# Moving the first layer norm's row normalisation from the Vector engine to GpSimd in the tail, and reordering the Vector engine's per-chunk steps

A Trainium2 kernel in raw Bass, reviewed for correctness before it was run.

## The reference

~~~python
import numpy as np
import jax
import jax.numpy as jnp
def _softmax(x, axis=-1):
    return jax.nn.softmax(x, axis=axis)
def _gelu(x):
    return jax.nn.gelu(x, approximate=True)
def _silu(x):
    return jax.nn.silu(x)
def _sigmoid(x):
    return jax.nn.sigmoid(x)
def _layernorm(x, axis=-1, eps=1e-05):
    m = jnp.mean(x, axis=axis, keepdims=True)
    v = jnp.var(x, axis=axis, keepdims=True)
    return (x - m) / jnp.sqrt(v + eps)
def _scatter_add(tgt, idx, src, axis=0):
    return tgt.at[idx].add(src)
def _segment_sum(src, seg, n):
    return jax.ops.segment_sum(src, seg, n)
kernel_name = 'mk_adj_resnorm_d2_adj_r2_2f964a'
def setup_inputs(seed: int=0):
    np.random.seed(seed)
    _w = jnp.asarray
    def _rec_inputs():
        import jax
        import jax.numpy as jnp
        _gk = jax.random.key(seed)
        x = -0.000929 + 1 * jax.random.normal(jax.random.fold_in(_gk, 1), (4096, 128), jnp.float32)
        _a = jax.random.bernoulli(jax.random.fold_in(_gk, 2), 0.00390625, (4096, 4096))
        _a = jnp.logical_or(_a, jnp.eye(4096, dtype=bool))
        _af = _a.astype(jnp.float32)
        _af = _af * jax.random.uniform(jax.random.fold_in(_gk, 3), (4096, 4096), jnp.float32, 0.05, 1)
        adj = _af
        return (x, adj)
    x, adj = _rec_inputs()
    def _L0_gnn_setup():
        import jax, jax.numpy as jnp
        import numpy as np
        N, H, HEADS = (2048, 128, 3)
        ALPHA = 0.2
        NEG_INF = -9000000000000000.0
        def _sign_adj(key, n, density):
            k1, k2 = jax.random.split(key)
            mask = jax.random.uniform(k1, (n, n)) < density
            sign = jnp.where(jax.random.uniform(k2, (n, n)) < 0.5, -1.0, 1.0)
            adj = jnp.where(mask, sign, 0.0).astype(jnp.float32)
            idx = jnp.arange(n)
            return adj.at[idx, idx].set(1.0)
        def _gru_cell(x, hstate, Wih, Whh, bih, bhh):
            gi = x @ Wih.T + bih
            gh = hstate @ Whh.T + bhh
            ir, iz, inn = jnp.split(gi, 3, axis=1)
            hr, hz, hn = jnp.split(gh, 3, axis=1)
            r = jax.nn.sigmoid(ir + hr)
            z = jax.nn.sigmoid(iz + hz)
            n = jnp.tanh(inn + r * hn)
            return (1.0 - z) * n + z * hstate
        def _gat_head(h, node_adj, edge_adj, W, a):
            hW = h @ W
            hp = (node_adj > 0).astype(hW.dtype) @ hW
            hm = (node_adj < 0).astype(hW.dtype) @ hW
            e_plus = jax.nn.leaky_relu(jnp.concatenate([hp, hm], axis=1) @ a, ALPHA)[:, 0]
            e_minus = jax.nn.leaky_relu(jnp.concatenate([hm, hp], axis=1) @ a, ALPHA)[:, 0]
            att = jnp.where(edge_adj > 0, e_plus[None, :], NEG_INF)
            att = jnp.where(edge_adj < 0, e_minus[None, :], att)
            att = jax.nn.softmax(att, axis=1)
            return att * edge_adj @ hW
        key = jax.random.key(seed)
        ks = jax.random.split(key, 16)
        std = 0.01
        gain = 1.414
        return {'h': jax.random.normal(ks[0], (N, H), jnp.float32), 'node_adj': _sign_adj(ks[1], N, 0.005), 'edge_adj': _sign_adj(ks[2], N, 0.005), 'gat_W': jax.random.normal(ks[3], (HEADS, H, H), jnp.float32) * (gain / np.sqrt(H, dtype=np.float32)), 'gat_a': jax.random.normal(ks[4], (HEADS, 2 * H, 1), jnp.float32) * 0.1, 'edge_Wih': jax.random.normal(ks[5], (3 * H, H), jnp.float32) * std, 'edge_Whh': jax.random.normal(ks[6], (3 * H, H), jnp.float32) * std, 'edge_bih': jnp.zeros((3 * H,), jnp.float32), 'edge_bhh': jnp.zeros((3 * H,), jnp.float32), 'node_Wih': jax.random.normal(ks[7], (3 * H, H), jnp.float32) * std, 'node_Whh': jax.random.normal(ks[8], (3 * H, H), jnp.float32) * std, 'node_bih': jnp.zeros((3 * H,), jnp.float32), 'node_bhh': jnp.zeros((3 * H,), jnp.float32)}
    _L0_gnn_all = _L0_gnn_setup()
    _L0_gnn_in = {k: v for k, v in _L0_gnn_all.items() if k in ('gat_W', 'gat_a', 'edge_Wih', 'edge_Whh', 'edge_bih', 'edge_bhh', 'node_Wih', 'node_Whh', 'node_bih', 'node_bhh')}
    del _L0_gnn_all
    def _L1_gnn_setup():
        import jax, jax.numpy as jnp
        import numpy as np
        N = 3072
        HID = 128
        T = 350
        DENSITY = 0.05
        key = jax.random.key(seed)
        k1, k2, k3, k4, k5, k6 = jax.random.split(key, 6)
        h = jax.random.normal(k1, (N, HID), dtype=jnp.float32)
        a = jax.random.uniform(k2, (N, N), dtype=jnp.float32)
        mask = jax.random.uniform(k3, (N, N)) < DENSITY
        adj = jnp.where(mask, a, 0.0)
        simlar = jax.random.normal(k4, (N, N), dtype=jnp.float32)
        s = 1.0 / np.sqrt(HID)
        W_proj = jax.random.uniform(k5, (HID, HID), minval=-s, maxval=s, dtype=jnp.float32)
        b_proj = jnp.zeros((HID,), dtype=jnp.float32)
        W_gcn = jax.random.uniform(k6, (HID, HID), minval=-s, maxval=s, dtype=jnp.float32)
        b_gcn = jnp.zeros((HID,), dtype=jnp.float32)
        return {'h': h, 'adj': adj, 'simlar': simlar, 'W_proj': W_proj, 'b_proj': b_proj, 'W_gcn': W_gcn, 'b_gcn': b_gcn}
    _L1_gnn_all = _L1_gnn_setup()
    _L1_gnn_in = {k: v for k, v in _L1_gnn_all.items() if k in ('W_proj', 'b_proj', 'W_gcn', 'b_gcn')}
    del _L1_gnn_all
    return {'x': x, 'adj': adj, 'L0_gnn_gat_W': _L0_gnn_in['gat_W'], 'L0_gnn_gat_a': _L0_gnn_in['gat_a'], 'L0_gnn_edge_Wih': _L0_gnn_in['edge_Wih'], 'L0_gnn_edge_Whh': _L0_gnn_in['edge_Whh'], 'L0_gnn_edge_bih': _L0_gnn_in['edge_bih'], 'L0_gnn_edge_bhh': _L0_gnn_in['edge_bhh'], 'L0_gnn_node_Wih': _L0_gnn_in['node_Wih'], 'L0_gnn_node_Whh': _L0_gnn_in['node_Whh'], 'L0_gnn_node_bih': _L0_gnn_in['node_bih'], 'L0_gnn_node_bhh': _L0_gnn_in['node_bhh'], 'L1_gnn_W_proj': _L1_gnn_in['W_proj'], 'L1_gnn_b_proj': _L1_gnn_in['b_proj'], 'L1_gnn_W_gcn': _L1_gnn_in['W_gcn'], 'L1_gnn_b_gcn': _L1_gnn_in['b_gcn']}
def reference(x, adj, L0_gnn_gat_W, L0_gnn_gat_a, L0_gnn_edge_Wih, L0_gnn_edge_Whh, L0_gnn_edge_bih, L0_gnn_edge_bhh, L0_gnn_node_Wih, L0_gnn_node_Whh, L0_gnn_node_bih, L0_gnn_node_bhh, L1_gnn_W_proj, L1_gnn_b_proj, L1_gnn_W_gcn, L1_gnn_b_gcn):
    import jax
    import jax.numpy as jnp
    def _L0_gnn_ref(h, node_adj, edge_adj, gat_W, gat_a, edge_Wih, edge_Whh, edge_bih, edge_bhh, node_Wih, node_Whh, node_bih, node_bhh):
        import jax, jax.numpy as jnp
        import numpy as np
        N, H, HEADS = (2048, 128, 3)
        ALPHA = 0.2
        NEG_INF = -9000000000000000.0
        def _sign_adj(key, n, density):
            k1, k2 = jax.random.split(key)
            mask = jax.random.uniform(k1, (n, n)) < density
            sign = jnp.where(jax.random.uniform(k2, (n, n)) < 0.5, -1.0, 1.0)
            adj = jnp.where(mask, sign, 0.0).astype(jnp.float32)
            idx = jnp.arange(n)
            return adj.at[idx, idx].set(1.0)
        def _gru_cell(x, hstate, Wih, Whh, bih, bhh):
            gi = x @ Wih.T + bih
            gh = hstate @ Whh.T + bhh
            ir, iz, inn = jnp.split(gi, 3, axis=1)
            hr, hz, hn = jnp.split(gh, 3, axis=1)
            r = jax.nn.sigmoid(ir + hr)
            z = jax.nn.sigmoid(iz + hz)
            n = jnp.tanh(inn + r * hn)
            return (1.0 - z) * n + z * hstate
        def _gat_head(h, node_adj, edge_adj, W, a):
            hW = h @ W
            hp = (node_adj > 0).astype(hW.dtype) @ hW
            hm = (node_adj < 0).astype(hW.dtype) @ hW
            e_plus = jax.nn.leaky_relu(jnp.concatenate([hp, hm], axis=1) @ a, ALPHA)[:, 0]
            e_minus = jax.nn.leaky_relu(jnp.concatenate([hm, hp], axis=1) @ a, ALPHA)[:, 0]
            att = jnp.where(edge_adj > 0, e_plus[None, :], NEG_INF)
            att = jnp.where(edge_adj < 0, e_minus[None, :], att)
            att = jax.nn.softmax(att, axis=1)
            return att * edge_adj @ hW
        dn = jnp.diag(node_adj)
        de = jnp.diag(edge_adj)
        idx = jnp.arange(node_adj.shape[0])
        node_adj_norm = node_adj.at[idx, idx].add(-dn)
        edge_adj_norm = edge_adj.at[idx, idx].add(-de)
        node_support = node_adj_norm @ h
        edge_output = _gru_cell(node_support, h, edge_Wih, edge_Whh, edge_bih, edge_bhh)
        edge_support = _gat_head(h, node_adj_norm, edge_adj_norm, gat_W[0], gat_a[0])
        for i in range(1, HEADS):
            edge_support = edge_support + _gat_head(h, node_adj_norm, edge_adj_norm, gat_W[i], gat_a[i])
        edge_support = edge_support / HEADS
        node_output = _gru_cell(edge_support, h, node_Wih, node_Whh, node_bih, node_bhh)
        return de[:, None] * edge_output + dn[:, None] * node_output
    def _L1_gnn_ref(h, adj, simlar, W_proj, b_proj, W_gcn, b_gcn):
        import jax, jax.numpy as jnp
        import numpy as np
        N = 3072
        HID = 128
        T = 350
        DENSITY = 0.05
        sim = jnp.tanh(adj * simlar)
        filt = sim * (adj > 0).astype(sim.dtype)
        vals, idx = jax.lax.top_k(filt, T)
        nnz = jnp.sum(filt != 0, axis=1)
        keep = jnp.arange(T)[None, :] < nnz[:, None]
        rows = jnp.arange(filt.shape[0])[:, None]
        new_adj = jnp.zeros_like(filt).at[rows, idx].set(jnp.where(keep, vals, 0.0))
        h2 = jnp.tanh(h @ W_proj + b_proj)
        feat = jax.nn.relu(new_adj @ (h2 @ W_gcn) + b_gcn)
        return feat
    x = _layernorm(x + _L0_gnn_ref(x, adj, adj, L0_gnn_gat_W, L0_gnn_gat_a, L0_gnn_edge_Wih, L0_gnn_edge_Whh, L0_gnn_edge_bih, L0_gnn_edge_bhh, L0_gnn_node_Wih, L0_gnn_node_Whh, L0_gnn_node_bih, L0_gnn_node_bhh), axis=-1)
    x = _layernorm(x + _L1_gnn_ref(x, adj, adj, L1_gnn_W_proj, L1_gnn_b_proj, L1_gnn_W_gcn, L1_gnn_b_gcn), axis=-1)
    return x
_drawn_inputs = setup_inputs
def setup_inputs(seed=0):
    import zlib
    import numpy as np
    out = dict(_drawn_inputs(seed))
    spreads = {'L0_gnn_edge_bih': (0.0, 0.334),
     'L0_gnn_edge_bhh': (0.0, 0.583),
     'L0_gnn_node_bih': (0.0, 0.37),
     'L0_gnn_node_bhh': (0.0, 0.582),
     'L1_gnn_b_proj': (0.0, 0.1),
     'L1_gnn_b_gcn': (0.0, 0.1)}
    factors = {'L0_gnn_gat_W': 6.338,
     'L0_gnn_gat_a': 6.823,
     'L0_gnn_edge_Whh': 4.184,
     'L0_gnn_node_Wih': 6.334,
     'L0_gnn_node_Whh': 4.12}
    for name, (base, spread) in spreads.items():
        noise = np.random.default_rng([zlib.crc32(name.encode()), seed]).standard_normal(out[name].shape)
        drawn = base * np.exp(spread * noise) if base else spread * noise
        out[name] = jnp.asarray(drawn.astype(out[name].dtype))
    for name, factor in factors.items():
        out[name] = (out[name] * factor).astype(out[name].dtype)
    return out
~~~

## The kernel before

This version passed the check below.

Parts that the change does not touch are left out, as marked.

~~~python
import math
from contextlib import ExitStack
import concourse.bass as bass
from concourse import mybir
ALU = mybir.AluOpType
ACT = mybir.ActivationFunctionType
AX_X = mybir.AxisListType.X
F32 = mybir.dt.float32
F32R = mybir.dt.float32r
BF16 = mybir.dt.bfloat16
I32 = mybir.dt.int32
P = 128
N = 4096
H = 128
HEADS = 3
NB = N // P
CHUNK = 4
CW = CHUNK * P
NCHUNK = NB // CHUNK
GRP = 8
NGRP = NB // GRP
QUARTER = N // 4
PIECE = 4
PW = PIECE * CW
NPIECE = NB // PIECE
NPIECES = NCHUNK * NPIECE
RING = 5
ALPHA = 0.2
NEG_INF = -9000000000000000.0
TOPK = 350
EPS = 1e-5
NPART = 3
NUV = 2 * HEADS
NST = 1 + NPART * NUV
ROWS = 32
LEVELS = 10
SPAN = 151.0
TOP = 80.0
LINES = 3 * LEVELS + 2
UNITS = HEADS * NCHUNK
STRIPS = P // LINES
NGROUP = UNITS // STRIPS
SCORE_MAX = 65536.0
TINY = 1e-33
F8 = mybir.dt.float8e4
NE = 1 + HEADS
LOWEST = -3.0e38
KINDS = ("edge", "node")
SCRATCH = {
# ... lines 50 to 56 left out
class Mem:
    def __init__(self, nc, ctx, tag=""):
        self.nc, self.ctx, self.tag = nc, ctx, tag
    def sb(self, name, shape, dt=F32):
        return self.ctx.enter_context(self.nc.sbuf_tensor(self.tag + name, shape, dt))
    def ps(self, name, shape, dt=F32):
        return self.ctx.enter_context(self.nc.psum_tensor(self.tag + name, shape, dt))
FIRST = [(c, g) for g in range(2, NPIECE) for c in range(2)] + [(c, g) for c in range(2) for g in range(2)]
X_WITH = [n for n, (c, g) in enumerate(FIRST) if c == 0]
# ... lines 66 to 89 left out
BY_TILE = 2
WARM = 7
UV_AFTER = 2 * NPIECE
MASKS_FIRST = UV_AFTER + 2
LAST_EARLY = 4
FLAG_STEPS = 10
# ... lines 96 to 115 left out
def support_phase(nc, sem, dram, keep):
# ... lines 117 to 127 left out
    with ExitStack() as ctx:
# ... lines 129 to 180 left out
        def gpsimd_program(pool):
            pool.wait_ge(const_ready, 80)
            for n in range(NPIECES):
# ... lines 184 to 187 left out
                for r in range(CHUNK):
                    one = pieces[:, n % RING, r, r * P:(r + 1) * P]
                    nc.gpsimd.tensor_tensor(one, one, off_diag[:, :], ALU.mult).then_inc(cleared, 1)
        def scalar_program(act):
            def count_below(n):
# ... lines 193 to 242 left out
        def vector_program(dve):
# ... lines 244 to 291 left out
            for k in range(NPART):
                nc.vector.tensor_copy(part[k], uv[:, :, :]).then_inc(split, 1)
                dve.wait_ge(split, 2 * k + 1)
                if k < NPART - 1:
                    nc.vector.tensor_tensor(uv[:, :, :], uv[:, :, :], part[k], ALU.subtract).then_inc(split, 1)
                    dve.wait_ge(split, 2 * k + 2)
            for n in range(MASKS_FIRST, NPIECES):
# ... lines 299 to 338 left out
            nc.vector.memset(back_col[:, :], MARGIN - TOP).then_inc(small, 1)
            nc.vector.tensor_tensor(dist[:, :, :], top, e, ALU.subtract).then_inc(small, 1)
            dve.wait_ge(small, 7)
            nc.vector.tensor_scalar(lev[:, :, :], dist[:, :, :], 1.0 / SPAN, -0.5, ALU.mult, ALU.add).then_inc(small, 1)
# ... lines 343 to 350 left out
            dve.wait_ge(small, 12)
            nc.vector.tensor_tensor(dist[:, :, :], e, ref[:, :, :], ALU.subtract).then_inc(small, 1)
            halves = [slice(0, NB // 2), slice(NB // 2, NB)]
            cut(halves[0])
            cut(halves[1])
            dve.wait_ge(exps, 1)
            for s in range(NPART):
                nc.vector.tensor_copy(value_parts[:, s, :, :], value[:, :, :]).then_inc(small, 1)
                dve.wait_ge(small, 14 + 2 * s)
                if s < NPART - 1:
                    nc.vector.tensor_tensor(value[:, :, :], value[:, :, :], value_parts[:, s, :, :], ALU.subtract).then_inc(small, 1)
                    dve.wait_ge(small, 15 + 2 * s)
            dve.wait_ge(totals, 1)
# ... lines 364 to 497 left out
def signed_scores_phase(nc, sem, dram, keep):
# ... lines 499 to 504 left out
    with ExitStack() as ctx:
# ... lines 506 to 534 left out
        def _(pool):
            with pool.Fori(0, NCHUNK // 2) as i:
                for b in range(2):
                    pool.wait_ge(loaded[b], 16 * CHUNK * (i + 1))
                    for r in range(CHUNK):
                        diag = a_t[b][:, r, bass.ds(((2 * i + b) * CHUNK + r) * P, P)]
                        nc.gpsimd.tensor_tensor(diag, diag, off_diag[:, :], ALU.mult).then_inc(cleared, 1)
        @block.vector
        def _(dve):
# ... lines 544 to 600 left out
UNIT = 2
NUNIT = NB // UNIT
SLOTS = 3
LEAD = 3
S_SLOTS = LEAD + 1
COLS = 8
# ... lines 607 to 613 left out
def signed_attention_phase(nc, sem, dram, keep):
# ... lines 615 to 626 left out
    with ExitStack() as ctx:
# ... lines 628 to 647 left out
        def _(sp):
# ... lines 649 to 662 left out
            sp.wait_ge(keep["small_loaded"], 16 * 5)
        @block.gpsimd
        def _(pool):
            per_tile = 8
            pool.wait_ge(diag_made, 1)
            with pool.Fori(0, NB // sets) as i:
                for b in range(sets):
                    t = sets * i + b
                    pool.wait_ge(bias_made, per_tile * (t + 1))
                    for buf in (bias[b], bias_neg):
                        diag = buf[:, bass.ds(t * P, P)]
                        nc.gpsimd.tensor_tensor(diag, diag, diag_bias[:, :], ALU.add).then_inc(bias_ready, 1)
        @block.scalar
        def _(act):
# ... lines 677 to 805 left out
def load_small(nc, engine, dram, keep, diagonal=True):
    with nc.allow_non_contiguous_dma(reason="biases and the diagonal"):
        for j, k in enumerate(KINDS):
            for s, w in enumerate(("_bih", "_bhh")):
# ... lines 810 to 815 left out
STEPS = 13
LOG_STEP, LOG_ZERO = math.log(2.0) / (1 << 23), -127.0 * math.log(2.0) + 0.03
MARGIN = 1.0
ROUND = 12582912.0
T_SLOTS = 6
AHEAD = 3
A_RING = 5
EARLY = 5
AT_FIRST = 2
SUMS_SLOT = 1
SHIFT_AT = (0, 22528)
PIECES_AT = SHIFT_AT[0] + 2 * HEADS * CW
TERMS_AT = PIECES_AT + A_RING * PW
Y_AT = SHIFT_AT[1] + 2 * HEADS * CW
ES_AT = NCHUNK * N - N
G_RING = 11
G_AT = (G_RING + 1) * PW
X1T_AT = G_RING * PW
H2T_AT = X1T_AT + 2 * CW
NEWTON = 3
ROOT_STEPS = 3 + 3 * NEWTON
ROOT_SEED = 1597463007.0
POOL_STEPS = 3 + 4 * NEWTON
ROOT_ON_ACT = NCHUNK - 1
READY = 3
W_SLOT, IN_SLOT = 3, 4
BUFFERS = ("edge_hid_n", "edge_r", "edge_z", "edge_n", "change", "both", "node_hid_n", "node_r",
           "node_z", "node_n", "mix")
BUFFER_SLOTS = (1, 2, 0)
END_PARTS = [(c, 0, CHUNK) for c in range(NCHUNK - 1)] + [(NCHUNK - 1, 0, CHUNK - 1), (NCHUNK - 1, CHUNK - 1, CHUNK)]
BIAS_FIRST = (len(END_PARTS) - 1,)
WEIGHT_LOADS = 8
CENTER_AT = (5, 10)
CENTER_KEPT_AT = (5, 20)
SCALED_BY_DVE = (NCHUNK - 2, NCHUNK - 1)
READS = ("z", "hid_n", "r")
def tail_programs(nc, sem, dram, keep, banks, m):
# ... lines 853 to 856 left out
    bias_step, mix_step, y_step, biased, cells, turned, rows_copied, stats_made, averaged, rooted = (
        sem("h_" + n) for n in ("bias_step", "mix_step", "y_step", "biased", "cells", "turned", "rows_copied", "stats_made", "averaged", "rooted"))
    x_done, projected, scaled, copied, centered, center_out = (
        sem("h_" + n) for n in ("x_done", "projected", "scaled", "copied", "centered", "center_out"))
    diag_loaded = [sem("h_diag_loaded0"), sem("h_diag_loaded1")]
    squared_a, filtered, products = sem("h_squared_a"), sem("h_filtered"), sem("h_products")
# ... lines 863 to 865 left out
    var_made, end_root = sem("h_var_made"), sem("h_end_root")
    ring, flat, ident, es, x1 = (keep[k] for k in ("ring", "flat", "ident", "es", "x_sb"))
    slots = ring[:, :, :, :].rearrange("p s k n -> p s (k n)")
    words = slots[:, W_SLOT, :]
# ... lines 870 to 883 left out
    g_all = flat[:, G_AT:G_AT + N].rearrange("p (t f) -> p t f", f=H)
    var, var2, root, root2, newton, newton2 = (m.sb("h_" + k, [P, NB]) for k in ("var", "var2", "root", "root2", "newton", "newton2"))
    stats, stats2 = (m.sb("h_" + k, [P, NB, 6]) for k in ("stats", "stats2"))
    moments, moments2 = (m.sb("h_" + k, [P, NB, 2]) for k in ("moments", "moments2"))
    bias_cols = m.sb("h_bias", [P, len(KINDS), 4])
    gate_bias = {k: {"rz": bias_cols[:, j, 0:2], "r": bias_cols[:, j, 0:1], "z": bias_cols[:, j, 1:2],
# ... lines 890 to 893 left out
    out_rows = dram["out"].rearrange("(t p) f -> p t f", p=P)
    def rows(c):
        return slice(c * CHUNK, (c + 1) * CHUNK)
    def part_rows(i):
# ... lines 898 to 922 left out
        nc.vector.scalar_tensor_tensor(piece(u), piece(u), 0.0, piece(u), ALU.max, ALU.mult).then_inc(squared_a, 1)
    def tanh(act, u):
        act.wait_ge(squared_a, u + 1)
        nc.scalar.activation(piece(u), piece(u), ACT.Tanh).then_inc(filtered, 1)
    def make_biases(dve):
        for j, k in enumerate(KINDS):
            rz, b_in, b_hid = gate_bias[k]["rz"], keep["biases"][:, j, 0, :], keep["biases"][:, j, 1, :]
            nc.vector.tensor_tensor(rz, b_in[:, 0:2], b_hid[:, 0:2], ALU.add).then_inc(bias_step, 1)
            dve.wait_ge(bias_step, 4 * j + 1)
            nc.vector.tensor_scalar(rz, rz, 0.5, None, ALU.mult).then_inc(bias_step, 1)
            nc.vector.tensor_copy(gate_bias[k]["in_n"], b_in[:, 2:3]).then_inc(bias_step, 1)
            nc.vector.tensor_copy(gate_bias[k]["hid_n"], b_hid[:, 2:3]).then_inc(bias_step, 1)
        nc.vector.memset(one_row[:, :], 1.0).then_inc(bias_step, 1)
        nc.vector.tensor_scalar(center, ident[:, :], 1.0 / H, None, ALU.subtract).then_inc(bias_step, 1)
    def center_weights(pe, bank):
        pe.wait_ge(w_loaded, 16 * WEIGHT_LOADS)
        pe.wait_ge(bias_step, 10)
        nc.tensor.matmul(bank[:, 0:H], center, w_proj, start=True, stop=True).then_inc(centered, 1)
    def keep_center(act, bank):
        act.wait_ge(centered, 1)
        nc.scalar.copy(w_center, bank[:, 0:H]).then_inc(center_out, 1)
    def pool_tail(pool):
        for c in range(NCHUNK):
            at, spread, (t, v, out) = POOL_STEPS * c, moments[:, rows(c), 1], (a[:, rows(c)] for a in (newton, var, root))
            pool.wait_ge(averaged, CHUNK * (c + 1))
            nc.gpsimd.tensor_scalar(t, spread, 1.0, EPS, ALU.mult, ALU.add).then_inc(rooted, 1)
            nc.gpsimd.tensor_scalar(v, spread, -0.5, -0.5 * EPS, ALU.mult, ALU.add).then_inc(rooted, 1)
            pool.wait_ge(rooted, at + 2)
            nc.gpsimd.tensor_scalar(out.bitcast(I32), t.bitcast(I32), -0.5, ROOT_SEED, ALU.mult, ALU.add).then_inc(rooted, 1)
            for j in range(NEWTON):
                pool.wait_ge(rooted, at + 4 * j + 3)
                nc.gpsimd.tensor_tensor(t, out, out, ALU.mult).then_inc(rooted, 1)
                pool.wait_ge(rooted, at + 4 * j + 4)
                nc.gpsimd.tensor_tensor(t, t, v, ALU.mult).then_inc(rooted, 1)
                pool.wait_ge(rooted, at + 4 * j + 5)
                nc.gpsimd.tensor_scalar(t, t, 1.5, None, ALU.add).then_inc(rooted, 1)
                pool.wait_ge(rooted, at + 4 * j + 6)
                nc.gpsimd.tensor_tensor(out, out, t, ALU.mult).then_inc(rooted, 1)
            if c not in SCALED_BY_DVE:
                pool.wait_ge(scaled, CHUNK * (c + 1))
                h = pre_h[c % 2].rearrange("p (r f) -> p r f", f=H)
                nc.gpsimd.tensor_tensor(h, h, b_proj.unsqueeze(1).broadcast_to([P, CHUNK, H]), ALU.add).then_inc(biased, 1)
    def sync_tail(sp):
        for c in range(2, NCHUNK):
            sp.wait_ge(gates_read["node"], 3 * (c - 1))
            sp.wait_ge(mix_step, 3 * (c - 1))
            load_in(sp, c)
            sp.wait_ge(cells, c - 1)
            load_diag(sp, c)
            load_unit(sp, READY + c - 2)
        for u in range(READY + NCHUNK - 2, G_RING):
            load_unit(sp, u)
        for u in range(G_RING, NPIECES):
            sp.wait_ge(products, u - G_RING + 1)
            load_unit(sp, u)
        for i in range(len(END_PARTS)):
            sp.wait_ge(finished, part_rows(i).stop)
            sp.dma_start(out_rows[:, part_rows(i), :], x1[:, part_rows(i), :]).then_inc(stored, 16)
    def scalar_tail(act, es_take_out, es_out):
        def read_z(k, c):
            if c:
                act.wait_ge(mix_step, 3 * c - 2)
                act.wait_ge(cell_step[k], c)
            act.wait_ge(gates_made[k], 4 * c + 1)
            nc.scalar.activation(z[k], gate_ps["z"][:, :], ACT.Tanh, bias=gate_bias[k]["z"], scale=0.5).then_inc(gates_read[k], 1)
        def read_hid(k, c):
            act.wait_ge(gates_made[k], 4 * c + 2)
            nc.scalar.activation(hid_n[k], gate_ps["hid_n"][:, :], ACT.Identity, bias=gate_bias[k]["hid_n"]).then_inc(gates_read[k], 1)
        def read_r(k, c):
            act.wait_ge(gates_made[k], 4 * c + 3)
            nc.scalar.activation(r[k], gate_ps["r"][:, :], ACT.Tanh, bias=gate_bias[k]["r"], scale=0.5).then_inc(gates_read[k], 1)
        def make_n(k, c):
            act.wait_ge(pre_step[k], 2 * (c + 1))
            if k == "node" and c:
                act.wait_ge(y_step, 2 * c - 1)
            nc.scalar.activation(n[k], hid_n[k], ACT.Tanh, bias=gate_bias[k]["in_n"]).then_inc(n_made[k], 1)
        def scale_h(c):
            act.wait_ge(rooted, POOL_STEPS * (c + 1))
            act.wait_ge(projected, c + 1)
            if c >= 2:
                act.wait_ge(copied, c - 1)
            for q in range(CHUNK):
                t = CHUNK * c + q
                nc.scalar.activation(pre_h[c % 2][:, q * P:(q + 1) * P], h_ps[c % 2][:, q * P:(q + 1) * P], ACT.Identity,
                                     scale=root[:, t:t + 1]).then_inc(scaled, 1)
        def copy_rows(c):
            act.wait_ge(turned, c + 1)
            nc.scalar.copy(x1[:, rows(c), :].rearrange("p r f -> p (r f)"), cell_ps[c % 2][:, :]).then_inc(rows_copied, 1)
        def make_h2(c):
            if c in SCALED_BY_DVE:
                act.wait_ge(scaled, CHUNK * (c + 1))
            else:
                act.wait_ge(biased, c + 1)
            nc.scalar.activation(g_all[:, rows(c), :].rearrange("p r f -> p (r f)"), pre_h[c % 2], ACT.Tanh).then_inc(copied, 1)
        def take_out(i):
            c, q, end = END_PARTS[i]
# ... lines 1019 to 1025 left out
        for c in range(NCHUNK):
# ... lines 1027 to 1035 left out
            make_n("edge", c)
            read_z("node", c)
            if c:
                copy_rows(c - 1)
            read_hid("node", c)
            if c >= 2:
                scale_h(c - 2)
            read_r("node", c)
            make_n("node", c)
        end = NCHUNK - 1
        make_h2(end - 2)
# ... lines 1047 to 1063 left out
    def vector_tail(dve):
        def pre_n(k, c):
            dve.wait_ge(gates_read[k], 3 * (c + 1))
            nc.vector.scalar_tensor_tensor(hid_n[k], r[k], 1.0, hid_n[k], ALU.add, ALU.mult).then_inc(pre_step[k], 1)
# ... lines 1068 to 1070 left out
        def weigh_x(c):
            for k in KINDS:
                dve.wait_ge(gates_read[k], 3 * c + 1)
            if c:
                dve.wait_ge(cells, c)
            nc.vector.scalar_tensor_tensor(mix, z["edge"], 2.0, z["node"], ALU.add, ALU.add).then_inc(mix_step, 1)
            dve.wait_ge(mix_step, 3 * c + 1)
            dve.wait_ge(diag_loaded[c % 2], 16 * (c // 2 + 1))
            nc.vector.scalar_tensor_tensor(mix, mix, 0.5, diag_rows[c % 2], ALU.mult, ALU.mult).then_inc(mix_step, 1)
            dve.wait_ge(mix_step, 3 * c + 2)
            nc.vector.scalar_tensor_tensor(mix, mix, 1.0, x_t[c % 2], ALU.add, ALU.mult).then_inc(mix_step, 1)
        def weigh_n(k, c):
            dve.wait_ge(n_made[k], c + 1)
            if c and k == "edge":
                dve.wait_ge(cells, c)
            out = change if k == "edge" else n[k]
            nc.vector.scalar_tensor_tensor(out, z[k], 1.0, n[k], ALU.subtract, ALU.mult).then_inc(cell_step[k], 1)
        def make_y(c):
            for k in KINDS:
                dve.wait_ge(cell_step[k], c + 1)
            nc.vector.tensor_tensor(change, change, n["node"], ALU.add).then_inc(y_step, 1)
            dve.wait_ge(y_step, 2 * c + 1)
            nc.vector.scalar_tensor_tensor(change, change, 0.5, diag_rows[c % 2], ALU.mult, ALU.mult).then_inc(y_step, 1)
            dve.wait_ge(y_step, 2 * c + 2)
            dve.wait_ge(mix_step, 3 * (c + 1))
            if c:
                dve.wait_ge(turned, c)
                dve.wait_ge(projected, c)
            nc.vector.tensor_tensor(both, mix, change, ALU.subtract).then_inc(cells, 1)
        def scale_h(c):
            dve.wait_ge(rooted, POOL_STEPS * (c + 1))
            dve.wait_ge(projected, c + 1)
            if c >= 2:
                dve.wait_ge(copied, c - 1)
            for q in range(CHUNK):
                t = CHUNK * c + q
                nc.vector.scalar_tensor_tensor(pre_h[c % 2][:, q * P:(q + 1) * P], h_ps[c % 2][:, q * P:(q + 1) * P], root[:, t:t + 1], b_proj,
                                               ALU.mult, ALU.add).then_inc(scaled, 1)
        def measure(tiles, buf, out, sem_stats, sem_averaged):
            for t in range(tiles.start, tiles.stop):
                nc.vector.bn_stats(buf[:, t, :], x1[:, t, :]).then_inc(sem_stats, 1)
            for t in range(tiles.start, tiles.stop):
                dve.wait_ge(sem_stats, t + 1)
                nc.vector.bn_aggr(out[:, t, :], buf[:, t, :]).then_inc(sem_averaged, 1)
        def normalize(tiles, out, roots, sem_out):
            for t in range(tiles.start, tiles.stop):
                nc.vector.tensor_scalar(x1[:, t, :], x1[:, t, :], out[:, t, 0:1], roots[:, t:t + 1], ALU.subtract, ALU.mult).then_inc(sem_out, 1)
        def measure_y(c):
            dve.wait_ge(rows_copied, c + 1)
            measure(rows(c), stats, moments, stats_made, averaged)
        def finish_x(c):
            normalize(rows(c), moments, root, x_done)
        def add_x1(i):
            tiles, (c, q, end) = part_rows(i), END_PARTS[i]
            n, source = end - q, back_ps[i % 2][:, q * P:end * P].rearrange("p (r f) -> p r f", f=H)
            dve.wait_ge(fed, i + 1)
            dve.wait_ge(x_done, tiles.stop)
            if i not in BIAS_FIRST:
                out = with_bias[:, 0:n * H].rearrange("p (r f) -> p r f", f=H)
                nc.vector.tensor_tensor(out, source, b_gcn.unsqueeze(1).broadcast_to([P, n, H]), ALU.add).then_inc(y2_step, 1)
                dve.wait_ge(y2_step, i + 1)
                source = out
            nc.vector.scalar_tensor_tensor(x1[:, tiles, :], source, 0.0, x1[:, tiles, :], ALU.max, ALU.add).then_inc(y2_done, 1)
            dve.wait_ge(y2_done, i + 1)
            measure(tiles, stats2, moments2, stats_made2, averaged2)
        def finish_y(i):
            tiles = part_rows(i)
            dve.wait_ge(averaged2, tiles.stop)
            spread = moments2[:, tiles, 1]
            if i < ROOT_ON_ACT:
                t, v, out, at = newton2[:, tiles], var2[:, tiles], root2[:, tiles], ROOT_STEPS * i
                nc.vector.tensor_scalar(t, spread, 1.0, EPS, ALU.mult, ALU.add).then_inc(rooted2, 1)
                nc.vector.tensor_scalar(v, spread, -0.5, -0.5 * EPS, ALU.mult, ALU.add).then_inc(rooted2, 1)
                dve.wait_ge(rooted2, at + 2)
                nc.vector.tensor_scalar(out.bitcast(I32), t.bitcast(I32), -0.5, ROOT_SEED, ALU.mult, ALU.add).then_inc(rooted2, 1)
                for j in range(NEWTON):
                    dve.wait_ge(rooted2, at + 3 * j + 3)
                    nc.vector.tensor_tensor(t, out, out, ALU.mult).then_inc(rooted2, 1)
                    dve.wait_ge(rooted2, at + 3 * j + 4)
                    nc.vector.tensor_tensor(t, t, v, ALU.mult).then_inc(rooted2, 1)
                    dve.wait_ge(rooted2, at + 3 * j + 5)
                    nc.vector.scalar_tensor_tensor(out, t, 1.5, out, ALU.add, ALU.mult).then_inc(rooted2, 1)
                dve.wait_ge(rooted2, ROOT_STEPS * (i + 1))
            else:
                nc.vector.tensor_scalar(var2[:, tiles], spread, 1.0, EPS, ALU.mult, ALU.add).then_inc(var_made, 1)
                dve.wait_ge(end_root, 2 * (i - ROOT_ON_ACT) + 1)
                nc.vector.reciprocal(root2[:, tiles], root2[:, tiles]).then_inc(end_root, 1)
                dve.wait_ge(end_root, 2 * (i - ROOT_ON_ACT) + 2)
            normalize(tiles, moments2, root2, finished)
        for c in range(NCHUNK):
            if c == 0:
                square_a(dve, 1)
            pre_n("edge", c)
            if c == 0:
                square_a(dve, 2)
            weigh_n("edge", c)
            weigh_x(c)
            pre_n("node", c)
            if c:
                measure_y(c - 1)
            weigh_n("node", c)
            make_y(c)
        end = NCHUNK - 1
        square_a(dve, 3)
        scale_h(end - 1)
        square_a(dve, 4)
        measure_y(end)
        square_a(dve, 5)
        square_a(dve, 6)
        scale_h(end)
        square_a(dve, 7)
        for u in range(NPIECE, NPIECES):
            square_a(dve, u)
            c, g = divmod(u, NPIECE)
            if g == 3:
                finish_x(c - 1)
            if c == end and g == 6:
                finish_x(end)
            if c < end and g == 5:
                add_x1(c - 1)
            if c < end and g == 7:
                finish_y(c - 1)
        add_x1(end - 1)
        finish_y(end - 1)
        for i in range(NCHUNK - 1, len(END_PARTS)):
            add_x1(i)
            finish_y(i)
    def tensor_tail(pe, combine, es_out):
        def gate(k, g, c):
            other, before = ("node", c) if k == "edge" else ("edge", c + 1)
            if before:
                if g == "in_n":
                    pe.wait_ge(pre_step[other], 2 * before)
                else:
                    pe.wait_ge(gates_read[other], 3 * before - 2 + READS.index(g))
            at = {"r": 0, "z": H, "in_n": 2 * H, "hid_n": 2 * H}[g]
            if g != "in_n":
                mm = nc.tensor.matmul(gate_ps[g][:, :], whh[k][:, at:at + H], x_t[c % 2], start=True, stop=g == "hid_n")
            if g != "hid_n":
                mm = nc.tensor.matmul(gate_ps[g][:, :], wih[k][:, at:at + H], ns_t[c % 2] if k == "edge" else es[:, c * CW:(c + 1) * CW],
                                      start=g == "in_n", stop=True)
            mm.then_inc(gates_made[k], 1)
        def turn_cells(c):
            pe.wait_ge(cells, c + 1)
            if c >= 2:
                pe.wait_ge(rows_copied, c - 1)
            for q in range(CHUNK):
                mm = nc.tensor.transpose(cell_ps[c % 2][:, q * P:(q + 1) * P], both[:, q * P:(q + 1) * P], ident[:, :])
            mm.then_inc(turned, 1)
        def project(c):
            pe.wait_ge(cells, c + 1)
            if c >= 2:
                pe.wait_ge(scaled, CHUNK * (c - 1))
            for q in range(CHUNK):
                mm = nc.tensor.matmul(h_ps[c % 2][:, q * P:(q + 1) * P], both[:, q * P:(q + 1) * P], w_center, start=True, stop=True)
            mm.then_inc(projected, 1)
        def graph(u, i, q=0, end=CHUNK, tiles=range(PIECE)):
            c, g = divmod(u, NPIECE)
            if c == 0:
                pe.wait_ge(copied, g + 1)
            pe.wait_ge(filtered, u + 1)
            if g == 0 and c < len(f_ps):
                if GATES[c] == "in_n":
                    pe.wait_ge(pre_step["node"], 2 * NCHUNK)
                else:
                    pe.wait_ge(gates_read["node"], 3 * NCHUNK - 2 + READS.index(GATES[c]))
            if g == 0 and i >= len(f_ps):
                pe.wait_ge(taken_out, i - len(f_ps) + 1)
            for j in tiles:
# ... lines 1240 to 1249 left out
        def feed(i):
# ... lines 1251 to 1253 left out
            pe.wait_ge(taken_out, i + 1)
            if i >= 2 and i not in BIAS_FIRST:
                pe.wait_ge(y2_done, i - 1)
            for t in range(q, end):
# ... lines 1258 to 1261 left out
        for c in range(NCHUNK):
# ... lines 1263 to 1269 left out
            pe.wait_ge(es_out, c + 1)
            gate("node", "z", c)
            if c >= 1:
                turn_cells(c - 1)
            gate("node", "hid_n", c)
            if c == 1:
                pe.wait_ge(center_out, 1)
                pe.wait_ge(es_out, NCHUNK)
            if c >= 1:
                project(c - 1)
            gate("node", "r", c)
            gate("node", "in_n", c)
        end = NCHUNK - 1
        graph(0, 0)
# ... lines 1284 to 1286 left out
        for u in range(2, end * NPIECE):
            c, g = divmod(u, NPIECE)
            graph(u, c)
            if c and g == 2:
                feed(c - 1)
        last = len(END_PARTS) - 1
# ... lines 1293 to 1303 left out
def on_dve(k):
    return 1 if k in (2, 4) or (k >= 12 and k % 2 == 0) else 2
def middle_phase(nc, sem, dram, keep):
    sums_done, sums_out, turned, step, shift_exps, move_exps, gaps_made, shifts_made, shifts_turned, shifts_out = (
# ... lines 1308 to 1316 left out
    with ExitStack() as ctx:
# ... lines 1318 to 1357 left out
        def sync_program(sp):
# ... lines 1359 to 1372 left out
            for n in range(NPIECES):
# ... lines 1374 to 1380 left out
                sp.dma_start(piece(n), dram["adj_c"][c, :, g * PIECE:(g + 1) * PIECE, :]).then_inc(loaded[n % A_RING], 16)
                if g == 5 and c + 1 < NCHUNK:
                    if c:
                        sp.wait_ge(y_scaled, HEADS * c)
# ... lines 1385 to 1393 left out
            for u in range(READY):
                last = max((n for n in range(NPIECES) if piece_at(n) < (u + 1) * PW and u * PW < piece_at(n) + PW), default=-1)
                if last >= 0:
                    sp.wait_ge(terms, PIECE * (last + 1))
# ... lines 1398 to 1403 left out
        def gpsimd_program(pool):
            for c in range(NCHUNK):
                n = NPIECE * c + c
                pool.wait_ge(loaded[n % A_RING], 16 * (n // A_RING + 1))
                for r in range(CHUNK):
                    one = piece(n)[:, r, r * P:(r + 1) * P]
                    nc.gpsimd.tensor_tensor(one, one, off_diag[:, :], ALU.mult).then_inc(cleared, 1)
            pool_tail(pool)
        def scalar_program(act):
# ... lines 1413 to 1459 left out
            for n in range(NB * NCHUNK):
# ... lines 1461 to 1466 left out
                if c + AT_FIRST < NGROUP:
# ... lines 1468 to 1471 left out
                    if k == 30:
                        rows_out(c + AT_FIRST)
                if n // NB and n % NB == 12:
                    es_take_out(n // NB - 1)
                if (c, k) == CENTER_KEPT_AT:
                    keep_center(act, rows_ps)
            scalar_tail(act, es_take_out, es_out)
        def vector_program(dve):
            def chain_levels(c):
# ... lines 1481 to 1495 left out
                nc.vector.tensor_tensor(gaps[:, :, :, :], middle[:, heads_of(c), :].unsqueeze(1).broadcast_to([P, CHUNK, STRIPS, LEVELS]),
                                        mid_shift[:, :, :].unsqueeze(3).broadcast_to([P, CHUNK, STRIPS, LEVELS]), ALU.subtract
                                        ).then_inc(gaps_made, 1)
                dve.wait_ge(gaps_made, c + 1)
                nc.vector.tensor_scalar(gaps[:, :, :, :], gaps[:, :, :, :], 1.0, None, ALU.min).then_inc(step, 1)
            def chain_shift(c):
# ... lines 1502 to 1518 left out
                dve.wait_ge(shifts_made, 2 * c + 1)
                nc.vector.tensor_tensor(moved[:, :, :], mid_shift[:, :, :], shift, ALU.subtract).then_inc(step, 1)
            def chain_den(c):
                n, out = STEPS * c, shifts[c % 2]
# ... lines 1523 to 1537 left out
            def gap(n):
# ... lines 1539 to 1545 left out
                for h in range(on_dve(k)):
                    last = nc.vector.tensor_scalar(term(n)[:, h, :], shift_of(c)[:, 0, h, :], e_cols[:, k, 1 + h:2 + h], 0.0,
                                                   ALU.subtract, ALU.max)
                last.then_inc(gaps_dve, 1)
            def make_terms(n):
# ... lines 1551 to 1716 left out
GATES = ("hid_n", "r", "z", "in_n")
def gate_phase(nc, sem, dram, keep):
# ... lines 1719 to 1724 left out
    with ExitStack() as ctx:
# ... lines 1726 to 1824 left out
        def _(dve):
            def pre_n(k, c):
                dve.wait_ge(gates_read[k], 3 * (c + 1))
                nc.vector.scalar_tensor_tensor(pre[k][:, :], r[k][:, :], 1.0, hid_n[k][:, :], ALU.add, ALU.mult).then_inc(pre_step[k], 1)
# ... lines 1829 to 1832 left out
            def make_cell(k, c, b):
                out, step = cell[k][:, :], cell_step[k]
                dve.wait_ge(n_made[k], c + 1)
                nc.vector.tensor_tensor(out, x_t[b][:, :], n[k][:, :], ALU.subtract).then_inc(step, 1)
                dve.wait_ge(step, 3 * c + 1)
                nc.vector.scalar_tensor_tensor(out, z[k][:, :], 1.0, out, ALU.add, ALU.mult).then_inc(step, 1)
# ... lines 1839 to 1847 left out
            def center(c):
# ... lines 1849 to 1854 left out
                dve.wait_ge(centered, 3 * c + 2)
                nc.vector.tensor_tensor(y, y, mu.unsqueeze(2).broadcast_to([P, CHUNK, H]), ALU.subtract).then_inc(centered, 1)
            def stage(c, b, i, before, after, long_before):
                if before:
                    pre_n("node", c - 1)
                if before:
                    make_cell("node", c - 1, 1 - b)
                    dve.wait_ge(cell_step["node"], 3 * c)
                    dve.wait_ge(cell_step["edge"], 3 * c)
                    nc.vector.tensor_tensor(both[:, :], cell["edge"][:, :], cell["node"][:, :], ALU.add).then_inc(cells, 1)
                if after:
                    pre_n("edge", c)
# ... lines 1867 to 1887 left out
def norm_phase(nc, sem, dram, keep):
# ... lines 1889 to 1891 left out
    with ExitStack() as ctx:
# ... lines 1893 to 1910 left out
        def _(dve):
            dve.wait_ge(keep["squared"], NB + 1)
            inverse_roots(nc, dve, var[:, :], root[:, :], keep["square_sums"][:, :], var_made, rooted)
            def finish_x(c):
                rows = slice(c * CHUNK, (c + 1) * CHUNK)
                nc.vector.tensor_tensor(x1[:, rows, :], x1[:, rows, :], root[:, rows].unsqueeze(2).broadcast_to([P, CHUNK, H]),
                                        ALU.mult).then_inc(x_done, 1)
            finish_x(0)
            finish_x(1)
# ... lines 1920 to 1927 left out
        def _(act):
            act.wait_ge(var_made, 1)
            nc.scalar.activation(root[:, :], var[:, :], ACT.Sqrt).then_inc(rooted, 1)
            act.wait_ge(w_loaded, 48)
            for c in range(NCHUNK + 1):
# ... lines 1933 to 1940 left out
        def _(pe):
            def turn(c):
                pe.wait_ge(x_done, c + 1)
                if c >= 2:
                    pe.wait_ge(x_copied, c - 1)
# ... lines 1946 to 1957 left out
            for c in range(NCHUNK):
# ... lines 1959 to 1968 left out
                mm.then_inc(multiplied, 1)
def inverse_roots(nc, dve, var, root, square_sums, var_made, rooted, part=0):
    nc.vector.tensor_scalar(var, square_sums, 1.0 / H, EPS, ALU.mult, ALU.add).then_inc(var_made, 1)
    dve.wait_ge(rooted, 2 * part + 1)
    nc.vector.reciprocal(root, root).then_inc(rooted, 1)
    dve.wait_ge(rooted, 2 * part + 2)
def load_graph_group(engine, dram, a_t, loaded, source, c, g):
# ... lines 1976 to 1981 left out
def graph_phase(nc, sem, dram, keep, source):
# ... lines 1983 to 1990 left out
    with ExitStack() as ctx:
# ... lines 1992 to 2004 left out
        def _(sp):
# ... lines 2006 to 2014 left out
            for c in range(NCHUNK):
                rows = slice(c * CHUNK, (c + 1) * CHUNK)
                sp.wait_ge(finished, c + 1)
                sp.dma_start(dram["out"].rearrange("(t p) f -> p t f", p=P)[:, rows, :], y2[:, rows, :]).then_inc(stored, 16)
            sp.wait_ge(stored, 16 * NCHUNK)
        @block.gpsimd
# ... lines 2021 to 2025 left out
        def _(dve):
# ... lines 2027 to 2031 left out
            def add_x1(c, b):
# ... lines 2033 to 2041 left out
                dve.wait_ge(centered, 3 * c + 2)
                nc.vector.tensor_tensor(y, y, mu.unsqueeze(2).broadcast_to([P, CHUNK, H]), ALU.subtract).then_inc(centered, 1)
            def finish(part, first, end):
                tiles = slice(first * CHUNK, end * CHUNK)
# ... lines 2046 to 2063 left out
        def _(act):
# ... lines 2065 to 2078 left out
            def take_root(part, first, end):
                tiles = slice(first * CHUNK, end * CHUNK)
                act.wait_ge(var_made, part + 1)
                nc.scalar.activation(root[:, tiles], var[:, tiles], ACT.Sqrt).then_inc(rooted, 1)
            def stage(c, b, before_last):
                tanh(c, b, 0)
# ... lines 2085 to 2128 left out
def top_k_phase(nc, sem, dram, keep):
    PAD = -TOPK % 8
    ROUNDS = (TOPK + PAD) // 8
    W = PAD + N
# ... lines 2133 to 2193 left out
def build(nc, dram):
    with ExitStack() as top:
        sems, spare = {}, []
        def sem(name):
            if name not in sems:
                sems[name] = spare.pop() if spare else top.enter_context(nc.semaphore(name))
# ... lines 2200 to 2297 left out
def kernel(**inputs):
# ... lines 2299 to 2302 left out
    for name, a in {**host_layout(inputs), **host_constants()}.items():
        arrays["in_" + name] = a
        dram[name] = nc.dram_tensor("in_" + name, a.shape, mybir.dt.from_np(a.dtype), kind="ExternalInput").ap()
    for name, shape in SCRATCH.items():
        dram[name] = nc.dram_tensor("scratch_" + name, shape, F32, kind="Internal").ap()
    dram["out"] = nc.dram_tensor("out", (N, H), F32, kind="ExternalOutput").ap()
# ... lines 2309 to 2311 left out
~~~

## The change

The tail's Vector engine is busy squaring adjacency pieces and finishing the output. The in-place normalisation of `x1` after the first block therefore moves to GpSimd, which already computes the inverse roots and is idle afterwards. `pool_tail` normalises all 32 row tiles once the last chunk's roots are computed and raises `x_done` per tile, which `add_x1` still awaits. `measure_y(c - 1)` also moves ahead of `pre_n("node", c)`, so that the Vector engine takes statistics while ScalarE is still reading the node gates.

~~~diff
--- before.py
+++ after.py
@@ -961,8 +961,11 @@
             if c not in SCALED_BY_DVE:
                 pool.wait_ge(scaled, CHUNK * (c + 1))
                 h = pre_h[c % 2].rearrange("p (r f) -> p r f", f=H)
                 nc.gpsimd.tensor_tensor(h, h, b_proj.unsqueeze(1).broadcast_to([P, CHUNK, H]), ALU.add).then_inc(biased, 1)
+        for c in range(NCHUNK):
+            for t in range(c * CHUNK, (c + 1) * CHUNK):
+                nc.gpsimd.tensor_scalar(x1[:, t, :], x1[:, t, :], moments[:, t, 0:1], root[:, t:t + 1], ALU.subtract, ALU.mult).then_inc(x_done, 1)
     def sync_tail(sp):
         for c in range(2, NCHUNK):
             sp.wait_ge(gates_read["node"], 3 * (c - 1))
             sp.wait_ge(mix_step, 3 * (c - 1))
@@ -1117,10 +1120,8 @@
                 nc.vector.tensor_scalar(x1[:, t, :], x1[:, t, :], out[:, t, 0:1], roots[:, t:t + 1], ALU.subtract, ALU.mult).then_inc(sem_out, 1)
         def measure_y(c):
             dve.wait_ge(rows_copied, c + 1)
             measure(rows(c), stats, moments, stats_made, averaged)
-        def finish_x(c):
-            normalize(rows(c), moments, root, x_done)
         def add_x1(i):
             tiles, (c, q, end) = part_rows(i), END_PARTS[i]
             n, source = end - q, back_ps[i % 2][:, q * P:end * P].rearrange("p (r f) -> p r f", f=H)
             dve.wait_ge(fed, i + 1)
@@ -1164,11 +1165,11 @@
             if c == 0:
                 square_a(dve, 2)
             weigh_n("edge", c)
             weigh_x(c)
-            pre_n("node", c)
             if c:
                 measure_y(c - 1)
+            pre_n("node", c)
             weigh_n("node", c)
             make_y(c)
         end = NCHUNK - 1
         square_a(dve, 3)
@@ -1181,12 +1182,8 @@
         square_a(dve, 7)
         for u in range(NPIECE, NPIECES):
             square_a(dve, u)
             c, g = divmod(u, NPIECE)
-            if g == 3:
-                finish_x(c - 1)
-            if c == end and g == 6:
-                finish_x(end)
             if c < end and g == 5:
                 add_x1(c - 1)
             if c < end and g == 7:
                 finish_y(c - 1)
~~~

## The check

The check is the build for the chip, then a run in the instruction-level simulator with its race detector on. The run must end, and the outputs must be finite and agree with the reference within bounds. The ways it can end:

A. it passes
B. a data race: two accesses to the same memory (SBUF, PSUM or DRAM) that nothing orders, a PSUM bank conflict among them
C. a semaphore race: a wait that different increments can meet, or an increment or clear that is not ordered with a wait and can change what the wait sees
D. deadlock or hang: instructions wait on each other for ever, whether the build finds the cycle, the simulator stops, or the run times out
E. NaN or inf turns up in an output or on the way
F. wrong values: finite, but they differ from the reference by more than the check allows
G. a read of memory that was never written or still holds another tile's data, or an access out of bounds
H. the build refuses the kernel: no space, an operand or instruction that the hardware rules do not allow, or a check of the builder such as low-precision accumulation
I. the chip stops the program with an error

## The review, before the run

**Reordering in `vector_tail`.** `measure_y(c - 1)` waits `rows_copied >= c`. ScalarE issues `copy_rows(c - 1)` after `read_z("node", c)` and before `read_hid` and `read_r("node", c)`. `pre_n("node", c)` needs `gates_read["node"] >= 3(c + 1)`, so the row copy always came before it. `copy_rows(c - 1)` needs `turned >= c`. PE issues that turn after `gate("node", "z", c)`, which needs the edge z gate read of chunk c and, by the wait just before it, `es_out >= c + 1`. No cycle appears, and the buffers of the two steps are disjoint.

**`x_done` counts.** The old `finish_x` gave 8 × 4 = 32 increments. GpSimd now gives 32, in tile order, as the only producer. `add_x1` waits `x_done >= tiles.stop`, with stops 4, 8, ..., 28, 31, 32. The count is met and has one source.

**Deadlock.** GpSimd's last outside waits are `averaged >= 32` and `scaled >= 24`. `measure_y(end)` runs on the Vector engine before any `add_x1`, and ScalarE raises `scaled` for chunks 0 to 5. Neither depends on `x_done`.

**`x1`.** ScalarE writes it in `copy_rows`. The Vector engine reads it in `bn_stats` after `rows_copied`, and `bn_aggr` waits for `stats_made` before raising `averaged`. GpSimd passes `averaged >= 32` in the chunk 7 trip, ahead of every normalisation. Both the write and the earlier reads are therefore ordered. Later Vector writes wait for `x_done`.

**`moments`.** It is written by `bn_aggr` and covered by the same `averaged` wait. The second norm uses `moments2`.

**`root`, the place that deserves the least trust.** GpSimd writes it itself. The final Newton step of each chunk is `nc.gpsimd.tensor_tensor(out, out, t, ALU.mult).then_inc(rooted, 1)`. `POOL_STEPS` is 15, so chunk c is complete at `rooted == 15(c + 1)`. What orders the new reads of `root[:, t:t + 1]` after those writes differs by chunk:

- Chunks 0 to 5: GpSimd waits `scaled >= 4(c + 1)`. ScalarE's `scale_h` raises that only after `act.wait_ge(rooted, POOL_STEPS * (c + 1))`. Ordered.
- Chunk 6: it is in `SCALED_BY_DVE`, so GpSimd has no `scaled` wait. The chunk 7 trip waits `rooted >= 105 + 2`, which includes increment 105. Ordered.
- Chunk 7: it is also in `SCALED_BY_DVE`. The last wait on `rooted` is `at + 4 * j + 6` with `at = 105` and `j = 2`, that is 119. The final write of `root[:, 28:32]` raises 120, and GpSimd never waits for 120. The new loop has no wait at all.

Tiles 28 to 31 thus read as pointer scalars four columns whose last writer has no observed completion. The 28 earlier normalisations lie between them, but they wait for nothing. The old code was covered because `scale_h(end)` on the Vector engine waited `rooted >= 120` before any `finish_x`. That wait does not constrain GpSimd.

Program order does not appear to be enough. Every other dependent pair in `pool_tail` has an explicit wait on GpSimd's own `rooted`. On the Vector engine, `finish_y` waits `rooted2, ROOT_STEPS * (i + 1)` before `normalize`. The Trainium skill's GPSIMD Engine Reference says completion gates only those who wait on the semaphore and does not hold back the next Pool instruction. Each core reads only its own partitions here, so the value would probably be right on silicon and in simulation. A happens-before race detector would still see an unordered write and read of `root[:, 28:32]`. The likeliest rescue is a detector that accepts program order on one engine at that distance.

A `pool.wait_ge(rooted, POOL_STEPS * NCHUNK)` before the new loop would close it.

**Build and numerics.** All operands are fp32 in SBUF, and both pointer scalars are [P, 1] fp32. The operation and order match the old `normalize`. No new memory is allocated, and no PSUM operand reaches GpSimd.

Chances: A 0.19, B 0.72, C 0.02, D 0.02, E 0.01, F 0.01, G 0.01, H 0.02, I 0.00.

Forecast: B

## The result

The version failed with a data race.

~~~text
RaceCondition: Single-core race (core 0)
READ(h_root) without proper synchronization with prior op WRITE(h_root) which is Pool instruction #196, but this READ is only synchronized with Pool instructions through #195.
Prior Instruction I-2309 :  PL TensorTensor wait:S[h_rooted]>=119 out=[dt.float32@h_root_set+28:[[32, 128], [1, 4]]] in=[dt.float32@h_root_set+28:[[32, 128], [1, 4]], dt.float32@h_newton_set+28:[[32, 128], [1, 4]]] op=AluOpType.mult  update:S[h_rooted]++1
Current Instruction I-2338 :  PL TensorScalarPtr out=[dt.float32@x_sb_set+3584:[[4096, 128], [1, 128]]] in=[dt.float32@x_sb_set+3584:[[4096, 128], [1, 128]], dt.float32@h_moments_set+56:[[64, 128], [1, 1]], dt.float32@h_root_set+28:[[32, 128], [1, 1]]] op0=AluOpType.subtract reverse0=False op1=AluOpType.mult reverse1=False apply_transpose=False is_tensor_scalar_addr=False is_scalar_tensor_tensor=False is_tensor_tensor_scan=False negate_second_output=False  update:S[h_x_done]++1
~~~

## The repair

A later version passed the same check. Against the failing version:

~~~diff
--- before.py
+++ after.py
@@ -957,18 +957,19 @@
                 pool.wait_ge(rooted, at + 4 * j + 5)
                 nc.gpsimd.tensor_scalar(t, t, 1.5, None, ALU.add).then_inc(rooted, 1)
                 pool.wait_ge(rooted, at + 4 * j + 6)
                 nc.gpsimd.tensor_tensor(out, out, t, ALU.mult).then_inc(rooted, 1)
             if c not in SCALED_BY_DVE:
                 pool.wait_ge(scaled, CHUNK * (c + 1))
                 h = pre_h[c % 2].rearrange("p (r f) -> p r f", f=H)
                 nc.gpsimd.tensor_tensor(h, h, b_proj.unsqueeze(1).broadcast_to([P, CHUNK, H]), ALU.add).then_inc(biased, 1)
         for c in range(NCHUNK):
+            pool.wait_ge(rooted, POOL_STEPS * (c + 1))
             for t in range(c * CHUNK, (c + 1) * CHUNK):
                 nc.gpsimd.tensor_scalar(x1[:, t, :], x1[:, t, :], moments[:, t, 0:1], root[:, t:t + 1], ALU.subtract, ALU.mult).then_inc(x_done, 1)
     def sync_tail(sp):
         for c in range(2, NCHUNK):
             sp.wait_ge(gates_read["node"], 3 * (c - 1))
             sp.wait_ge(mix_step, 3 * (c - 1))
             load_in(sp, c)
             sp.wait_ge(cells, c - 1)
             load_diag(sp, c)
~~~

## Why

**The cause.** The new loop at the end of `pool_tail` reads `root[:, t:t + 1]` on GpSimd, and for the last four tiles nothing orders that read after the write.

`POOL_STEPS` is 3 + 4 × 3 = 15, and chunk 7 starts at `at` = 105. Its last wait is `pool.wait_ge(rooted, at + 4 * j + 6)` with `j` = 2, which is 119. After it comes `nc.gpsimd.tensor_tensor(out, out, t, ALU.mult).then_inc(rooted, 1)`. That instruction writes `root[:, 28:32]` and raises `rooted` to 120.

GpSimd never waits for 120. Chunk 7 is in `SCALED_BY_DVE`, so the `scaled` wait is skipped as well, and the new loop contained no wait.

**The message.** The prior instruction is a Pool TensorTensor multiply with `wait:S[h_rooted]>=119` and output `h_root_set+28`, four columns wide. That is the final Newton product of chunk 7.

The current instruction reads `x_sb_set+3584`, `h_moments_set+56` and `h_root_set+28`. Since 3584 = 28 × 128 and 56 = 28 × 2, it is the normalisation of tile 28, the first of chunk 7. The numbers I-2309 and I-2338 are 29 apart, which fits the 28 normalisations of tiles 0 to 27 in between.

The text "only synchronized with Pool instructions through #195" is the wait for 119. Increment 119 comes from `nc.gpsimd.tensor_scalar(t, t, 1.5, None, ALU.add)`, the instruction just before the write, #196. The detector therefore does not take program order on Pool as synchronisation, even across 28 instructions.

Tiles 0 to 27 were not reported. Pool alone raises `rooted`, so having seen 119 covers every root of chunks 0 to 6, the last of which is complete at 105.

**What the move lost.** In the old version the normalisation ran on the Vector engine. There `scale_h(end)` waits `dve.wait_ge(rooted, POOL_STEPS * (c + 1))`, which is 120, before the loop that called `finish_x`. That wait is still in the code, but it holds only the Vector engine.

**The repair.** The one added line is `pool.wait_ge(rooted, POOL_STEPS * (c + 1))` before each chunk's four normalisations. At `c` = 7 it waits for 120, which is met only when the final write has completed. This is a real ordering edge, so it cures the fault and does not merely silence the check.

It cannot hang, because the increments it awaits come from Pool instructions issued earlier. For `c` = 0 to 6 it asks for 15 to 105, already reached once 119 was seen. Those seven waits add no order.

**What has nothing to do with it.** The earlier `measure_y(c - 1)`, the removed `finish_x` calls, the per-tile `x_done` increments and the new GpSimd accesses to `x1` and `moments` all stay unchanged in the version that passed.

**Not settled.** The log shows one race. By the code, tiles 29 to 31 read the other three columns of the same unordered write, but no report for them is shown. A single wait for 120 ahead of the loop should be enough (not run). Whether the failing version computed right values was not shown.

## On a chip

Harm on a chip is possible but not shown. The Trainium skill's GPSIMD Engine Reference says a Pool instruction's completion holds back only what waits on its semaphore, and reports stale reads when another core wrote the partitions. Here each core would read its own partitions, 28 instructions after the write. The page does not say whether that case is safe.

## The review in hindsight

The review named the fault, the columns and a repair of the same kind, one wait for 120 ahead of the loop. The step that decided it was to ask, for each chunk, which wait on GpSimd itself follows the last write of `root`. It worked this out as "that is 119" against a final increment of 120, and added "GpSimd never waits for 120." The message shows the wait for 119 and the write after it that nothing on Pool awaits.

It also saw why the old code was safe: the wait for 120 sat on the Vector engine and did not move with the work.

It left one question open, whether the detector would accept program order on one engine at that distance. It leaned the right way from the code, since every other dependent pair in `pool_tail` waits on `rooted`.

There was no flaw that mattered. The route through ScalarE's `scaled` for chunks 0 to 5 was longer than needed: the wait for 119 on Pool's own semaphore already covers chunks 0 to 6.

## What to carry to other kernels

When work moves to another engine, list the waits that protected its inputs on the old engine and find each one again on the new engine. If the new engine is itself the producer, check that it waits for its own last increment. A chain whose waits sit before each step leaves its final step unawaited, and this race detector does not accept program order on Pool instead, even 28 instructions later.
